# A change to a kernel

A Trainium2 kernel in Tile for eight cores. Each change is traced through the code before it is run; then its result is given, and at the end why.

## The inputs

From the reference program:

~~~python
kernel_name = 'mk_adaln_d1_jaxref_r8_b30915'
~~~

The reference program's inputs, by name, type and shape, before any split over the cores:

~~~text
L0_attn_x: bfloat16 [4, 256, 256]
L0_attn_Wq: bfloat16 [256, 2048]
L0_attn_Wk: bfloat16 [256, 512]
L0_attn_Wv: bfloat16 [256, 512]
L0_attn_Wo: bfloat16 [2048, 256]
L0_ffn_gate_w: bfloat16 [16, 256]
L0_ffn_sgate_w: bfloat16 [1, 256]
L0_ffn_w13: bfloat16 [16, 352, 256]
L0_ffn_w2: bfloat16 [16, 256, 176]
L0_ffn_shared_gate_up_w: bfloat16 [1408, 256]
L0_ffn_shared_down_w: bfloat16 [256, 704]
L0_c: bfloat16 [4, 256]
L0_wmod: bfloat16 [256, 1536]
~~~

## The kernel

This version passes the check below. Lines that stand in the diff are not repeated here, as marked.

~~~python
import ml_dtypes
import numpy as np
from concourse import mybir, bass
from concourse.libnrt import PhysicalAddress, get_dma_mask_from_physical, logical_to_physical_core_id
BF = mybir.dt.bfloat16
F = mybir.dt.float32
ALU = mybir.AluOpType
ACT = mybir.ActivationFunctionType
AX = mybir.AxisListType
PSUM = bass.MemoryType.PSUM
POOL = mybir.EngineType.Pool
def input_shard_spec():
    b = ("core_a", "core_b")
    return {
        "L0_attn_x": (b, None, None),
        "L0_c": (b, None),
        "L0_attn_Wq": (None, "hbm"),
        "L0_attn_Wk": (None, "hbm"),
        "L0_attn_Wv": (None, "hbm"),
        "L0_attn_Wo": ("hbm", None),
        "L0_ffn_w13": ("hbm", None, None),
        "L0_ffn_w2": ("hbm", None, None),
        "L0_ffn_shared_down_w": (None, "hbm"),
    }
def _peer(arm, rank):
# ... lines 26 to 42 stand in the diff
            sel[par, par * 8 + p // 16, p] = 1.0
# ... lines 44 to 217 stand in the diff
                    if j < 11:
                        T.transpose(p[:, jj, hh * 128:(hh + 1) * 128], w2c[:, hh, j::11], ident)
# ... lines 220 to 385 stand in the diff
~~~

## The check

Each version is built for the chip and then run in the instruction-level simulator with its race detector on. The run must end, and the outputs must be finite and agree with the reference within bounds. A version can fail by a data race, a semaphore race, a deadlock, NaN or inf, wrong values, a read of memory that it has not written, or a refusal by the build. The simulator fills memory that was never written with NaN and refuses most reads of bytes that still belong to an earlier tile. Tile gives a tile its slot at its first write; tiles of one tag take their slots in the order in which the code first writes them, while other ready work may be reordered; a deadlock over slots is found when the kernel is built. The race detector takes semaphore waits and drains, with what follows from them, as order. Queue order serves between TensorE's matmuls and transposes, except in the row-tile case below; on another engine it does not order a compute instruction's write after an earlier compute instruction's read, whatever the distance. It also counts as data races, when nothing orders them, two engines on one PSUM bank and 32-partition quadrant, reads included; two matmuls from different row tiles of one tiling mode into one bank and quadrant; and two Pool instructions in which different Q7 cores both read or both write the same 16 partitions, the cores being counted from each operand's start partition. A wait on an engine's compute instruction covers its earlier compute instructions. Most reads of SBUF or PSUM bytes last written under another tensor's name are refused, padding included.

## Change 1, to the kernel above

~~~diff
--- before.py
+++ after.py
@@ -26,17 +26,21 @@
     lg = arm.logical - arm.logical % 8 + rank
     ph = logical_to_physical_core_id(lg, arm.node_id_4 & 1, trn_type="TRN2")
     return PhysicalAddress.from_phys(ph), get_dma_mask_from_physical(arm.pa.phys, ph)
+PE, DVE, SPE, ACTE = mybir.EngineType.PE, mybir.EngineType.DVE, mybir.EngineType.SP, mybir.EngineType.Activation
+def _peer_mask(arm, r):
+    base = arm.logical - arm.logical % 8
+    src = logical_to_physical_core_id(base + r, arm.node_id_4 & 1, trn_type="TRN2")
+    dst = logical_to_physical_core_id(base, arm.node_id_4 & 1, trn_type="TRN2")
+    return get_dma_mask_from_physical(src, dst)
 def _consts():
     d, s = 128, 256
     inv = 1.0 / (10000.0 ** (np.arange(0, d, 2, dtype=np.float32) / d))
     fr = np.arange(s, dtype=np.float32)[:, None] * inv[None, :]
     emb = np.concatenate([fr, fr], axis=1).T
-    cos, sin = np.cos(emb), np.sin(emb)
     ident = np.eye(128)
     mask = np.where(np.arange(128)[None, :] > np.arange(128)[:, None], -1e30, 0.0)
-    sgn = np.where(np.arange(128) < 64, -1.0, 1.0)[:, None]
-    sc = d ** -0.5
-    tab = np.concatenate([ident, mask, cos, sin, cos * sc, sin * sgn * sc, sin * sc, -cos * sgn * sc], axis=1)
+    r = d ** -0.25
+    tab = np.concatenate([ident, mask, np.cos(emb) * r, np.sin(emb) * r], axis=1)
     sel = np.zeros((2, 17, 256), np.float32)
     for par in range(2):
         for p in range(128):
@@ -44,174 +48,256 @@
         sel[par, 16, 128:] = 1.0
     return tab.astype(ml_dtypes.bfloat16), sel.astype(ml_dtypes.bfloat16)
 def kernel(tc, ins, outs):
+    with tc.manual_schedule(engines={PE, DVE, SPE, ACTE, POOL}):
+        _body(tc, ins, outs)
+def _body(tc, ins, outs):
     nc = tc.nc
     V, S, G, T, SP = nc.vector, nc.scalar, nc.gpsimd, nc.tensor, nc.sync
     tab_np, sel_np = _consts()
     tab_d = nc.inline_tensor(tab_np, name="ctab")
     sel_d = nc.inline_tensor(sel_np, name="csel")
-    par = SP.partition_id() % 2
     out = outs[0]
     with tc.tile_pool(name="w", bufs=1) as wp, \
          tc.tile_pool(name="k", bufs=2) as kp, \
          tc.tile_pool(name="ps", bufs=1, space=PSUM) as pp:
-        def ps(shape, dt=F, tag="a", bufs=4):
-            return pp.tile(shape, dt, name="ps_" + tag, tag=tag, bufs=bufs)
-        x_sb = wp.tile([128, 2, 256], BF, name="x_sb")
+        BUFS = {"a": 3, "t": 2, "o": 1, "m": 1, "acc": 1}
+        def ps(shape, dt=F, tag="a"):
+            return pp.tile(shape, dt, name="ps_" + tag, tag=tag, bufs=BUFS[tag])
+        def sb(shape, dt, name):
+            return wp.tile(shape, dt, name=name)
+        x_sb = sb([128, 2, 256], BF, "x_sb")
         SP.dma_start(out=x_sb[:], in_=ins["L0_attn_x"][0].rearrange("(n p) d -> p n d", p=128))
-        tab = wp.tile([128, 1792], BF, name="tab")
-        S.dma_start(out=tab[:, 0:256], in_=tab_d[:, 0:256])
-        c_sb = wp.tile([128, 2], BF, name="c_sb")
+        c_sb = sb([128, 2], BF, "c_sb")
         with nc.allow_non_contiguous_dma(reason="256 values, hidden on partitions"):
             S.dma_start(out=c_sb[:], in_=ins["L0_c"][0].rearrange("(k p) -> p k", p=128))
         wm_d = ins["L0_wmod"][:, :].rearrange("(k p) n -> p k n", p=128)
-        wm = wp.tile([128, 2, 1536], BF, name="wm")
+        wm = sb([128, 2, 1536], BF, "wm")
         SP.dma_start(out=wm[:, :, 0:512], in_=wm_d[:, :, 0:512])
-        def wload(name, cols):
-            t = wp.tile([128, 2, cols], BF, name=name)
-            return t
-        wk, wv, wq = wload("wk", 256), wload("wv", 256), wload("wq", 1024)
+        im = sb([128, 256], BF, "im")
+        S.dma_start(out=im[:], in_=tab_d[:, 0:256])
+        wk, wv, wq = sb([128, 2, 256], BF, "wk"), sb([128, 2, 256], BF, "wv"), sb([128, 2, 1024], BF, "wq")
         SP.dma_start(out=wk[:], in_=ins["L0_attn_Wk"][:, :].rearrange("(k p) n -> p k n", p=128))
-        S.dma_start(out=tab[:, 256:1792], in_=tab_d[:, 256:1792])
+        tk = sb([128, 2, 2, 256], BF, "tk")
+        S.dma_start(out=tk[:, 0], in_=tab_d[:, 256:768].rearrange("p (c t) -> p c t", c=2))
         wq_d = ins["L0_attn_Wq"][:, :].rearrange("(k p) n -> p k n", p=128)
         SP.dma_start(out=wq[:, :, 0:512], in_=wq_d[:, :, 0:512])
         SP.dma_start(out=wv[:], in_=ins["L0_attn_Wv"][:, :].rearrange("(k p) n -> p k n", p=128))
         SP.dma_start(out=wq[:, :, 512:1024], in_=wq_d[:, :, 512:1024])
-        wo = wp.tile([128, 8, 256], BF, name="wo")
+        SP.dma_start(out=wm[:, :, 512:1536], in_=wm_d[:, :, 512:1536])
+        wo = sb([128, 8, 256], BF, "wo")
         SP.dma_start(out=wo[:], in_=ins["L0_attn_Wo"][:, :].rearrange("(h p) n -> p h n", p=128))
-        SP.dma_start(out=wm[:, :, 512:1536], in_=wm_d[:, :, 512:1536])
-        gate_sb = wp.tile([17, 256], BF, name="gate_sb")
+        par = SP.partition_id() % 2
+        w13T = sb([128, 2, 2816], BF, "w13T")
+        SP.dma_start_transpose(out=w13T[:], in_=ins["L0_ffn_w13"][:, :, :].flatten_outer_dims())
+        sguT = sb([128, 2, 2, 352], BF, "sguT")
+        sgu_d = ins["L0_ffn_shared_gate_up_w"]
+        for gu in range(2):
+            SP.dma_start_transpose(out=sguT[:, :, gu, :], in_=sgu_d[bass.ds(par * 352 + gu * 704, 352), :])
+        gate_sb = sb([17, 256], BF, "gate_sb")
         SP.dma_start(out=gate_sb[0:16, :], in_=ins["L0_ffn_gate_w"][:, :])
         SP.dma_start(out=gate_sb[16:17, :], in_=ins["L0_ffn_sgate_w"][:, :])
-        sel = wp.tile([17, 256], BF, name="sel")
+        w2n = sb([128, 8, 2, 176], BF, "w2n")
+        SP.dma_start(out=w2n[:], in_=ins["L0_ffn_w2"][:, :, :].rearrange("e (p n) i -> p e n i", n=2))
+        sdn = sb([128, 2, 352], BF, "sdn")
+        SP.dma_start(out=sdn[:], in_=ins["L0_ffn_shared_down_w"][:, :].rearrange("(p n) i -> p n i", n=2))
+        sel = sb([17, 256], BF, "sel")
         SP.dma_start(out=sel[:], in_=sel_d[bass.ds(par, 1), :, :].rearrange("o e p -> (o e) p"))
-        w2n = wp.tile([128, 8, 2, 176], BF, name="w2n")
-        SP.dma_start(out=w2n[:], in_=ins["L0_ffn_w2"][:, :, :].rearrange("e (p n) i -> p e n i", n=2))
-        w2c = wp.tile([128, 2, 1408], BF, name="w2c")
-        for n in range(2):
-            G.tensor_copy(w2c[:, n, :].rearrange("p (e i) -> p e i", e=8), w2n[:, :, n, :])
-        sdn = wp.tile([128, 2, 352], BF, name="sdn")
-        SP.dma_start(out=sdn[:], in_=ins["L0_ffn_shared_down_w"][:, :].rearrange("(p n) i -> p n i", n=2))
-        w13T = wp.tile([128, 2, 2816], BF, name="w13T")
-        w13P = wp.tile([128, 2, 2, 1408], BF, name="w13P")
-        sguT = wp.tile([128, 2, 2, 352], BF, name="sguT")
-        sgu_d = ins["L0_ffn_shared_gate_up_w"]
-        SP.dma_start_transpose(out=w13T[:], in_=ins["L0_ffn_w13"][:, :, :].flatten_outer_dims())
-        for gu in range(2):
-            SP.dma_start_transpose(out=sguT[:, :, gu, :], in_=sgu_d[bass.ds(par * 352 + gu * 704, 352), :])
-        for k in range(2):
-            G.tensor_copy(w13P[:, k].rearrange("p g (e i) -> p g e i", e=8),
-                          w13T[:, k, :].rearrange("p (e g i) -> p g e i", e=8, g=2))
-        ident = tab[:, 0:128]
-        mask = tab[:, 128:256]
-        cs_q = tab[:, 256:768].rearrange("p (c t) -> p c t", c=2)
-        cs_k1 = tab[:, 768:1280].rearrange("p (c t) -> p c t", c=2)
-        cs_k2 = tab[:, 1280:1792].rearrange("p (c t) -> p c t", c=2)
-        recv1 = [wp.tile([128, 256], BF, name=f"recv1_{t}") for t in range(2)]
-        recv2 = [wp.tile([128, 8, 256], BF, name=f"recv2_{t}") for t in range(2)]
+        ident = im[:, 0:128]
+        mask = im[:, 128:256]
+        warm = sb([128, 512], BF, "warm")
+        V.memset(warm[:], 0.0)
+        pw_ = ps([128, 512], F, "acc")
+        for _ in range(9):
+            T.matmul(pw_[:], lhsT=warm[:, 0:128], rhs=warm[:], start=True, stop=True)
+        mhalf = sb([128, 2], F, "mhalf")
+        G.memset(mhalf[:], -0.5)
+        ebase = sb([128, 16], F, "ebase")
+        G.memset(ebase[:], float(np.e))
+        sgn = sb([128, 2], F, "sgn")
+        G.memset(sgn[0:64, 0:1], -1.0)
+        G.memset(sgn[64:128, 0:1], 1.0)
+        G.memset(sgn[0:64, 1:2], 1.0)
+        G.memset(sgn[64:128, 1:2], -1.0)
+        recv1 = [sb([128, 256], BF, f"recv1_{t}") for t in range(2)]
+        recv2 = [sb([128, 8, 256], BF, f"recv2_{t}") for t in range(2)]
         for t in range(2):
-            G.memset(recv2[t][:], 0.0)
-        identf = wp.tile([128, 128], F, name="identf")
-        V.tensor_copy(identf[:], ident)
-        mhalf = wp.tile([128, 1], F, name="mhalf")
-        G.memset(mhalf[:], -0.5)
-        def layernorm(src, dst_ap, name):
-            st = kp.tile([128, 6], F, name=name + "st")
-            V.bn_stats(st[:], src)
-            mv = kp.tile([128, 2], F, name=name + "mv")
-            V.bn_aggr(mv[:], st[:])
-            rs = kp.tile([128, 1], F, name=name + "rs")
-            ve = kp.tile([128, 1], F, name=name + "ve")
-            G.tensor_scalar(ve[:], mv[:, 1:2], 1e-5, None, ALU.add)
-            G.tensor_tensor(rs[:], ve[:], mhalf[:], ALU.pow)
-            V.tensor_scalar(dst_ap, src, mv[:, 0:1], rs[:], ALU.subtract, ALU.mult)
-        def modulate_T(xh, hT, t, s1, s0):
-            p = ps([128, 2, 128], F, "t", 2)
+            V.memset(recv2[t][:], 0.0)
+        def lnorm(srcs, outs_, name):
+            n = len(srcs)
+            mv = kp.tile([128, n, 2], F, name=name + "mv")
+            for i, s_ in enumerate(srcs):
+                st = kp.tile([128, 6], F, name=name + f"st{i}")
+                V.bn_stats(st[:], s_)
+                V.bn_aggr(mv[:, i, :], st[:])
+            ve = kp.tile([128, n], F, name=name + "ve")
+            V.tensor_scalar(ve[:], mv[:, :, 1], 1e-5, None, ALU.add)
+            rs = kp.tile([128, n], F, name=name + "rs")
+            G.tensor_tensor(rs[:], ve[:], mhalf[:, 0:n], ALU.pow)
+            for i, s_ in enumerate(srcs):
+                V.tensor_scalar(outs_[i], s_, mv[:, i, 0:1], rs[:, i:i + 1], ALU.subtract, ALU.mult)
+        def modulate_T(xh, hT, t, s1, s0, tag):
+            p = ps([128, 2, 128], F, tag)
             for k in range(2):
                 T.transpose(p[:, k, :], xh[:, k * 128:(k + 1) * 128], identf[:])
-            for k in range(2):
-                V.tensor_scalar(hT[:, k, t * 128:(t + 1) * 128], p[:, k, :], s1[:, k:k + 1], s0[:, k:k + 1], ALU.mult, ALU.add)
-        th = wp.tile([128, 2], F, name="th")
+            V.tensor_scalar(hT[:, 0, t * 128:(t + 1) * 128], p[:, 0, :], s1[:, 0:1], s0[:, 0:1], ALU.mult, ALU.add)
+            S.activation(hT[:, 1, t * 128:(t + 1) * 128], p[:, 1, :], ACT.Identity, bias=s0[:, 1:2], scale=s1[:, 1:2])
+        th = sb([128, 2], F, "th")
         S.activation(th[:], c_sb[:], ACT.Tanh, scale=0.5)
-        sc2 = wp.tile([128, 2], F, name="sc2")
-        V.scalar_tensor_tensor(sc2[:], th[:], 1.0, c_sb[:], ALU.add, ALU.mult)
-        V.tensor_scalar(sc2[:], sc2[:], 0.5, None, ALU.mult)
-        scb = wp.tile([128, 2, 2], BF, name="scb")
+        ch = sb([128, 2], F, "ch")
+        G.tensor_scalar(ch[:], c_sb[:], 0.5, None, ALU.mult)
+        identf = sb([128, 128], F, "identf")
+        xh = [sb([128, 256], F, f"xh{t}") for t in range(2)]
+        sc2 = sb([128, 2], F, "sc2")
+        scb = sb([128, 2, 2], BF, "scb")
+        mv = sb([128, 2, 2], F, "l1mv")
+        for i in range(2):
+            st = kp.tile([128, 6], F, name="l1st")
+            V.bn_stats(st[:], x_sb[:, i, :])
+            V.bn_aggr(mv[:, i, :], st[:])
+        ve = sb([128, 2], F, "l1ve")
+        V.tensor_scalar(ve[:], mv[:, :, 1], 1e-5, None, ALU.add)
+        rs = sb([128, 2], F, "l1rs")
+        G.tensor_tensor(rs[:], ve[:], mhalf[:], ALU.pow)
+        V.tensor_copy(identf[:], ident)
+        V.scalar_tensor_tensor(sc2[:], th[:], 1.0, ch[:], ALU.add, ALU.mult)
         V.tensor_copy(scb[:, 0, :], sc2[:])
         V.tensor_tensor(scb[:, 1, :], sc2[:], scb[:, 0, :], ALU.subtract)
-        scr = wp.tile([128, 2, 2, 128], BF, name="scr")
-        V.tensor_copy(scr[:], scb[:].unsqueeze(3).to_broadcast([128, 2, 2, 128]))
+        for i in range(2):
+            V.tensor_scalar(xh[i][:], x_sb[:, i, :], mv[:, i, 0:1], rs[:, i:i + 1], ALU.subtract, ALU.mult)
         kz = [(k, z) for k in range(2) for z in range(2)]
-        def modcols(base, name):
-            p = ps([128, 4], F, "a")
+        def modcols(base, name, tag):
+            p = ps([128, 4], F, tag)
             for j in range(4):
                 for k, z in kz:
                     T.matmul(p[:, j:j + 1], lhsT=wm[:, k, base + j * 128: base + (j + 1) * 128], rhs=scb[:, z, k:k + 1], start=(k + z == 0), stop=(k + z == 2))
-            m = wp.tile([128, 4], F, name=name)
+            m = sb([128, 4], F, name)
             V.tensor_copy(m[:, 0:2], p[:, 0:2])
             V.tensor_scalar(m[:, 2:4], p[:, 2:4], 1.0, None, ALU.add)
             return m
-        xh = [kp.tile([128, 256], F, name=f"xh{t}") for t in range(2)]
+        G.tensor_scalar(tk[:, 1, 0, :], tk[:, 0, 1, :], sgn[:, 0:1], None, ALU.mult)
+        G.tensor_scalar(tk[:, 1, 1, :], tk[:, 0, 0, :], sgn[:, 1:2], None, ALU.mult)
+        scr = sb([128, 2, 2, 128], BF, "scr")
+        m1 = modcols(0, "mod1", "m")
+        hT = sb([128, 2, 256], BF, "hT")
         for t in range(2):
-            layernorm(x_sb[:, t, :], xh[t][:], f"l1{t}")
-        m1 = modcols(0, "mod1")
-        hT = wp.tile([128, 2, 256], BF, name="hT")
-        for t in range(2):
-            modulate_T(xh[t], hT, t, m1[:, 2:4], m1[:, 0:2])
-        k1 = [wp.tile([128, 256], BF, name=f"k1_{j}") for j in range(2)]
-        k2 = [wp.tile([128, 256], BF, name=f"k2_{j}") for j in range(2)]
-        for j in range(2):
-            p = ps([128, 2, 256])
+            modulate_T(xh[t], hT, t, m1[:, 2:4], m1[:, 0:2], "t")
+        kk = [sb([128, 2, 256], BF, f"kk{h}") for h in range(2)]
+        v_sb = sb([128, 2, 256], BF, "v_sb")
+        ab = {}
+        oT = sb([128, 2, 8, 128], BF, "oT")
+        tab_k = tk[:].rearrange("p u c t -> p c u t")
+        def Kp(h, t):
+            ts = slice(t * 128, (t + 1) * 128)
+            p = ps([128, 2, 128], F, "a")
             for k in range(2):
-                T.matmul(p[:, 0, :], lhsT=wk[:, k, j * 128:(j + 1) * 128], rhs=hT[:, k, :], start=(k == 0), stop=(k == 1))
+                T.matmul(p[:, 0, :], lhsT=wk[:, k, h * 128:(h + 1) * 128], rhs=hT[:, k, ts], start=(k == 0), stop=(k == 1))
             for k in range(2):
                 for half in range(2):
-                    T.matmul(p[half * 64:(half + 1) * 64, 1, :], lhsT=wk[:, k, j * 128 + (1 - half) * 64: j * 128 + (2 - half) * 64], rhs=hT[:, k, :], start=(k == 0), stop=(k == 1), tile_position=(0, half * 64))
-            for dst, cs in ((k1[j], cs_k1), (k2[j], cs_k2)):
-                tmp = kp.tile([128, 2, 256], F, name="ktmp")
-                V.tensor_tensor(tmp[:], p[:], cs, ALU.mult)
-                V.tensor_tensor(dst[:], tmp[:, 0, :], tmp[:, 1, :], ALU.add)
-        v_sb = wp.tile([128, 2, 256], BF, name="v_sb")
-        p = ps([128, 2, 256])
-        for t in range(2):
+                    T.matmul(p[half * 64:(half + 1) * 64, 1, :], lhsT=wk[:, k, h * 128 + (1 - half) * 64: h * 128 + (2 - half) * 64], rhs=hT[:, k, ts], start=(k == 0), stop=(k == 1), tile_position=(0, half * 64))
+            tmp = kp.tile([128, 2, 2, 128], F, name="ktmp")
+            V.tensor_tensor(tmp[:], p[:].unsqueeze(1).to_broadcast([128, 2, 2, 128]), tab_k[:, :, :, ts], ALU.mult)
+            G.tensor_tensor(kk[h][:, :, ts], tmp[:, :, 0, :], tmp[:, :, 1, :], ALU.add)
+        qps = {}
+        def Qpe(t, g):
+            p = ps([128, 4, 128], F, "a")
+            for i in range(4):
+                h = g * 4 + i
+                for k in range(2):
+                    T.matmul(p[:, i, :], lhsT=wq[:, k, h * 128:(h + 1) * 128], rhs=hT[:, k, t * 128:(t + 1) * 128], start=(k == 0), stop=(k == 1))
+            qps[t, g] = p
+        def Qab(t, g):
+            a = sb([128, 4, 2, 128], BF, f"ab{t}{g}")
+            V.tensor_tensor(a[:], qps[t, g][:].unsqueeze(2).to_broadcast([128, 4, 2, 128]),
+                            tk[:, 0, :, t * 128:(t + 1) * 128].unsqueeze(1).to_broadcast([128, 4, 2, 128]), ALU.mult)
+            ab[t, g] = a
+        def Vp():
+            p = ps([128, 2, 256], F, "o")
+            for t in range(2):
+                for k in range(2):
+                    T.matmul(p[:, t, :], lhsT=hT[:, k, t * 128:(t + 1) * 128], rhs=wv[:, k, :], start=(k == 0), stop=(k == 1))
+            S.copy(v_sb[:], p[:])
+        st_ = {}
+        def Sc(t, g, h0=0):
+            w = 128 * (t + 1)
+            n = 4 // (t + 1)
+            if h0 == 0:
+                st_[t, g] = (sb([128, 4, w], BF, f"pr{t}{g}"), sb([128, 4], F, f"nm{t}{g}"), sb([128, 4], F, f"ss{t}{g}"))
+            pr, nm, ss = st_[t, g]
+            sp_ = ps([128, n, w], F, "a")
+            for i in range(n):
+                for ci in range(2):
+                    T.matmul(sp_[:, i, :], lhsT=ab[t, g][:, h0 + i, ci, :], rhs=kk[g][:, ci, 0:w], start=(ci == 0), stop=False)
+                T.matmul(sp_[:, i, t * 128:w], lhsT=ident, rhs=mask, start=False, stop=True)
+            V.tensor_reduce(nm[:, h0:h0 + n], sp_[:], AX.X, ALU.max, negate=True)
+            for i in range(n):
+                h = h0 + i
+                S.activation(pr[:, h, :], sp_[:, i, :], ACT.Exp, bias=nm[:, h:h + 1], scale=1.0, accum_out=ss[:, h:h + 1])
+        dg = {}
+        def Dg(t, g):
+            pr, nm, ss = st_[t, g]
+            rc = sb([128, 4], BF, f"rc{t}{g}")
+            with nc.allow_low_precision(reason="probabilities are bf16"):
+                V.reciprocal(rc[:], ss[:])
+            d = sb([128, 4, 128], BF, f"dg{t}{g}")
+            G.tensor_tensor(d[:], ident.unsqueeze(1).to_broadcast([128, 4, 128]), rc[:].unsqueeze(2).to_broadcast([128, 4, 128]), ALU.mult)
+            dg[t, g] = d
+        pts = {}
+        def PT(t, g, kb, eng=None):
+            pr = st_[t, g][0]
+            p = ps([128, 4, 128], F, "t")
+            for h in range(4):
+                T.matmul(p[:, h, :], lhsT=pr[:, h, kb * 128:(kb + 1) * 128], rhs=dg[t, g][:, h, :], start=True, stop=True)
+            o = sb([128, 4, 128], BF, f"pts{t}{g}{kb}")
+            if eng is V:
+                V.tensor_copy(o[:], p[:])
+            else:
+                S.copy(o[:], p[:])
+            pts[t, g, kb] = o
+        def O(t, g, eng=None):
+            p = ps([128, 4, 128], F, "o")
+            for kb in range(t + 1):
+                T.matmul(p[:], lhsT=v_sb[:, kb, g * 128:(g + 1) * 128], rhs=pts[t, g, kb][:], start=(kb == 0), stop=(kb == t))
+            d = oT[:, t, g * 4:(g + 1) * 4, :]
+            if eng is V:
+                V.tensor_copy(d, p[:])
+            else:
+                S.copy(d, p[:])
+        gB = sb([128, 2, 256], F, "gB")
+        def gates():
+            G.tensor_copy(scr[:], scb[:].unsqueeze(3).to_broadcast([128, 2, 2, 128]))
+            p = ps([128, 2, 256], F, "m")
+            for gi, base in enumerate((512, 1280)):
+                for k, z in kz:
+                    T.matmul(p[:, gi, :], lhsT=scr[:, z, k, :], rhs=wm[:, k, base:base + 256], start=(k + z == 0), stop=(k + z == 2))
+            gx = sb([128, 2, 256], F, "gx")
+            S.activation(gx[:], p[:], ACT.Copy, scale=2.0)
+            return gx
+        def gates2(gx):
+            cl, sg_ = sb([128, 2, 256], F, "gcl"), sb([128, 2, 256], F, "gsg")
+            for gi in range(2):
+                G.tensor_scalar(cl[:, gi], gx[:, gi], -0.5, 0.5, ALU.max, ALU.min)
+                G.tensor_scalar(sg_[:, gi], gx[:, gi], 0.0, 0.5, ALU.is_ge, ALU.subtract)
+                G.tensor_tensor(cl[:, gi], gx[:, gi], cl[:, gi], ALU.subtract)
+                G.tensor_tensor(gB[:, gi], cl[:, gi], sg_[:, gi], ALU.add)
+        gateT = sb([128, 2, 17], BF, "gateT")
+        def gate_T():
+            p = ps([128, 2, 32], BF, "m")
             for k in range(2):
-                T.matmul(p[:, t, :], lhsT=hT[:, k, t * 128:(t + 1) * 128], rhs=wv[:, k, :], start=(k == 0), stop=(k == 1))
-        S.copy(v_sb[:], p[:])
-        ab = [wp.tile([128, 4, 2, 256], BF, name=f"ab{g}") for g in range(2)]
-        for g in range(2):
-            for hp in range(2):
-                p = ps([128, 2, 256])
-                for i in range(2):
-                    h = g * 4 + hp * 2 + i
-                    for k in range(2):
-                        T.matmul(p[:, i, :], lhsT=wq[:, k, h * 128:(h + 1) * 128], rhs=hT[:, k, :], start=(k == 0), stop=(k == 1))
-                V.tensor_tensor(ab[g][:, hp * 2:hp * 2 + 2],
-                                p[:].unsqueeze(2).to_broadcast([128, 2, 2, 256]),
-                                cs_q.unsqueeze(1).to_broadcast([128, 2, 2, 256]), ALU.mult)
-        m2 = modcols(768, "mod2")
-        gB = []
-        for gi, base in enumerate((512, 1280)):
-            p = ps([128, 256])
-            for k, z in kz:
-                T.matmul(p[:], lhsT=scr[:, z, k, :], rhs=wm[:, k, base:base + 256], start=(k + z == 0), stop=(k + z == 2))
-            gx = kp.tile([128, 256], F, name="gx")
-            S.copy(gx[:], p[:])
-            sg_ = kp.tile([128, 256], F, name="gsgn")
-            G.tensor_scalar(sg_[:], gx[:], 0.0, 2.0, ALU.is_ge, ALU.mult)
-            G.tensor_scalar(sg_[:], sg_[:], -1.0, None, ALU.add)
-            G.tensor_tensor(gx[:], gx[:], sg_[:], ALU.mult)
-            G.tensor_scalar(gx[:], gx[:], 0.25, None, ALU.max)
-            g_ = wp.tile([128, 256], F, name=f"gB{gi}")
-            G.tensor_tensor(g_[:], gx[:], sg_[:], ALU.mult)
-            gB.append(g_)
-        p = ps([128, 2, 32], BF, "t", 2)
-        for k in range(2):
-            T.transpose(p[:, k, 0:17], gate_sb[:, k * 128:(k + 1) * 128], ident[0:17, 0:17])
-        gateT = wp.tile([128, 2, 17], BF, name="gateT")
-        V.tensor_copy(gateT[:], p[:, :, 0:17])
-        w2T = wp.tile([128, 14, 256], BF, name="w2T")
-        for j0 in range(0, 14, 4):
+                T.transpose(p[:, k, 0:17], gate_sb[:, k * 128:(k + 1) * 128], ident[0:17, 0:17])
+            V.tensor_copy(gateT[:], p[:, :, 0:17])
+        w13P = sb([128, 2, 2, 1408], BF, "w13P")
+        def compact13(k, gu, eng):
+            o = w13P[:, k, gu, :].rearrange("p (e i) -> p e i", e=8)
+            i = w13T[:, k, :].rearrange("p (e g i) -> p e g i", e=8, g=2)[:, :, gu, :]
+            (eng.copy if eng is S else eng.tensor_copy)(o, i)
+        w2c = sb([128, 2, 1408], BF, "w2c")
+        def compact2(n, eng):
+            o = w2c[:, n, :].rearrange("p (e i) -> p e i", e=8)
+            (eng.copy if eng is S else eng.tensor_copy)(o, w2n[:, :, n, :])
+        w2T = sb([128, 14, 256], BF, "w2T")
+        def w2tr(j0, eng, tag="t"):
             n = min(4, 14 - j0)
-            p = ps([128, 4, 256], BF, "t", 2)
+            p = ps([128, 4, 256], BF, tag)
             for jj in range(n):
                 j = j0 + jj
                 for hh in range(2):
@@ -220,166 +306,218 @@
                     else:
                         c0, c1 = (j - 11) * 128, min(352, (j - 10) * 128)
                         T.transpose(p[0:c1 - c0, jj, hh * 128:(hh + 1) * 128], sdn[:, hh, c0:c1], ident)
+            cp = eng.copy if eng is S else eng.tensor_copy
             if j0 + n < 14:
-                V.tensor_copy(w2T[:, j0:j0 + n, :], p[:, 0:n, :])
+                cp(w2T[:, j0:j0 + n, :], p[:, 0:n, :])
             else:
-                V.tensor_copy(w2T[:, j0:j0 + 1, :], p[:, 0:1, :])
-                V.tensor_copy(w2T[0:96, j0 + 1:j0 + 2, :], p[0:96, 1:2, :])
-        oT = wp.tile([128, 8, 2, 128], BF, name="oT")
-        x1 = [wp.tile([128, 256], F, name=f"x1_{t}") for t in range(2)]
-        h2T = wp.tile([128, 2, 256], BF, name="h2T")
+                cp(w2T[:, j0:j0 + 1, :], p[:, 0:1, :])
+                cp(w2T[0:96, j0 + 1:j0 + 2, :], p[0:96, 1:2, :])
+        part = [sb([128, 256], BF, f"part{t}") for t in range(2)]
+        xp = [sb([128, 256], F, f"xp{t}") for t in range(2)]
+        x1 = [sb([128, 256], F, f"x1_{t}") for t in range(2)]
+        h2T = sb([128, 2, 256], BF, "h2T")
+        y = [sb([128, 256], BF, f"y{t}") for t in range(2)]
+        def Wo(t):
+            p = ps([128, 256], F, "o")
+            for h in range(8):
+                T.matmul(p[:], lhsT=oT[:, t, h, :], rhs=wo[:, h, :], start=(h == 0), stop=(h == 7))
+            V.scalar_tensor_tensor(part[t][:], p[:], 0.5, gB[:, 0], ALU.mult, ALU.mult)
+        pmask = [0]
+        def send1(cc, t):
+            for arm in tc.SwitchCoreId([POOL], n=256):
+                pa, m = _peer(arm, (arm.logical % 8) ^ 1)
+                pmask[0] = bin(m).count("1")
+                cc.remote_dma(recv1[t][:], part[t][:], remote_sem=cc.sems[t], pid=pa.pnc, routing_id=pa.rid, dma_engine_mask=m)
+            V.tensor_tensor(xp[t][:], part[t][:], x_sb[:, t, :], ALU.add)
+        def wait1(cc, t):
+            cc.wait_inc(cc.sems[t], pmask[0], acquire=[recv1[t][:]])
+        def mid(t):
+            V.tensor_tensor(x1[t][:], xp[t][:], recv1[t][:], ALU.add)
+            xh2 = sb([128, 256], F, f"xh2{t}")
+            lnorm([x1[t][:]], [xh2[:]], f"l2{t}")
+            modulate_T(xh2, h2T, t, m2[:, 2:4], m2[:, 0:2], "m")
+        cB = {}
+        def router_a(t):
+            p = ps([128, 17], F, "m")
+            for k in range(2):
+                T.matmul(p[:], lhsT=h2T[:, k, t * 128:(t + 1) * 128], rhs=gateT[:, k, :], start=(k == 0), stop=(k == 1))
+            m8 = sb([128, 8], F, f"m8{t}")
+            V.max(m8[:], p[:, 0:16])
+            d = sb([128, 16], F, f"rd{t}")
+            V.tensor_scalar(d[:], p[:, 0:16], m8[:, 0:1], None, ALU.subtract)
+            e = sb([128, 16], F, f"re{t}")
+            G.tensor_tensor(e[:], ebase[:], d[:], ALU.pow)
+            sg_ = sb([128, 1], F, f"rsg{t}")
+            S.activation(sg_[:], p[:, 16:17], ACT.Tanh, scale=0.5)
+            V.memset(m8[:, 4:8], 3.0e38)
+            lg = sb([128, 16], F, f"rl{t}")
+            V.tensor_copy(lg[:], p[:, 0:16])
+            rep = sb([128, 16], F, f"rr{t}")
+            V.match_replace(rep[:], m8[:], lg[:], -3.0e38)
+            V.tensor_tensor(rep[:], rep[:], lg[:], ALU.not_equal)
+            es = sb([128, 1], F, f"res{t}")
+            V.tensor_reduce(es[:], e[:], AX.X, ALU.add)
+            V.reciprocal(es[:], es[:])
+            cf = sb([128, 17], BF, f"cf{t}")
+            V.scalar_tensor_tensor(cf[:, 0:16], e[:], es[:], rep[:], ALU.mult, ALU.mult)
+            V.tensor_scalar(cf[:, 16:17], sg_[:], 0.5, 0.5, ALU.mult, ALU.add)
+            return cf
+        def router_b(t, cf):
+            pc = ps([17, 128], BF, "m")
+            T.transpose(pc[:], cf[:], ident)
+            cT = sb([17, 128], BF, f"cT{t}")
+            S.copy(cT[:], pc[:])
+            pb = ps([128, 2, 128], F, "m")
+            for i in range(2):
+                T.matmul(pb[:, i, :], lhsT=sel[:, i * 128:(i + 1) * 128], rhs=cT[:], start=True, stop=True)
+            c_ = sb([128, 2, 128], BF, f"cB{t}")
+            S.copy(c_[:], pb[:])
+            cB[t] = c_
+        mm = [sb([128, 14, 128], BF, f"mm{t}") for t in range(2)]
+        hh_ = [sb([128, 14, 128], BF, f"hh{t}") for t in range(2)]
+        def gu(t, j0):
+            pg = ps([128, 2, 2, 128], F, "a" if (j0 // 2) % 2 == 0 else "t")
+            for jj in range(2):
+                j = j0 + jj
+                for g_ in range(2):
+                    for k in range(2):
+                        if j < 11:
+                            w_ = w13P[:, k, g_, j::11]
+                            o_ = pg[:, g_, jj, :]
+                        else:
+                            c0, c1 = (j - 11) * 128, min(352, (j - 10) * 128)
+                            w_ = sguT[:, k, g_, c0:c1]
+                            o_ = pg[0:c1 - c0, g_, jj, :]
+                        T.matmul(o_, lhsT=w_, rhs=h2T[:, k, t * 128:(t + 1) * 128], start=(k == 0), stop=(k == 1))
+            sg = kp.tile([128, 2, 128], BF, name="sg", bufs=3)
+            for a, b, r in [(0, 2, 128)] if j0 + 1 < 13 else [(0, 1, 128), (1, 2, 96)]:
+                S.activation(sg[0:r, a:b], pg[0:r, 0, a:b], ACT.Silu)
+                V.tensor_tensor(mm[t][0:r, j0 + a:j0 + b], pg[0:r, 1, a:b], sg[0:r, a:b], ALU.mult)
+        def coef(t, a, b):
+            i = 0 if a < 11 else 1
+            r = 96 if a == 13 else 128
+            V.tensor_tensor(hh_[t][0:r, a:b], mm[t][0:r, a:b], cB[t][0:r, i:i + 1, :].to_broadcast([r, b - a, 128]), ALU.mult)
+        accs = {}
+        def down(t, a, b):
+            if a == 0:
+                accs[t] = ps([128, 256], F, "acc")
+            for j in range(a, b):
+                r = 96 if j == 13 else 128
+                T.matmul(accs[t][:], lhsT=hh_[t][0:r, j, :], rhs=w2T[0:r, j, :].rearrange("p (n q) -> p q n", n=2), start=(j == 0), stop=(j == 13))
+        def fin(t):
+            yt = sb([128, 256], F, f"yt{t}")
+            V.scalar_tensor_tensor(yt[:], accs[t][:], 0.5, gB[:, 1], ALU.mult, ALU.mult)
+            V.scalar_tensor_tensor(y[t][:], x1[t][:], 0.5, yt[:], ALU.mult, ALU.add)
+        def send2(cc, t):
+            for arm in tc.SwitchCoreId([POOL], n=256):
+                me = arm.logical % 8
+                pa, m = _peer(arm, 0)
+                cc.remote_dma(recv2[t][:, me, :], y[t][:], remote_sem=cc.sems[2 + t], pid=pa.pnc, routing_id=pa.rid, dma_engine_mask=m)
+                if me == 0 and t == 1:
+                    wait2(cc, arm, t)
+        def wait2(cc, arm, t):
+            tot = sum(bin(_peer_mask(arm, r)).count("1") for r in range(8))
+            cc.wait_inc(cc.sems[2 + t], tot, acquire=[recv2[t][:]])
+        def store(t):
+            for b0 in (0, 2):
+                o = sb([128, 2, 256], BF, f"o{t}{b0}")
+                V.tensor_tensor(o[:], recv2[t][:, 2 * b0:2 * b0 + 4:2, :], recv2[t][:, 2 * b0 + 1:2 * b0 + 4:2, :], ALU.add)
+                SP.dma_start(out=out[b0:b0 + 2, t * 128:(t + 1) * 128, :].rearrange("b p d -> p b d"), in_=o[:])
+        Kp(0, 0)
+        Qpe(0, 0)
+        Qab(0, 0)
+        Kp(1, 0)
+        Qpe(0, 1)
+        Sc(0, 0)
+        Vp()
+        Qab(0, 1)
+        Sc(0, 1)
+        Kp(0, 1)
+        Dg(0, 0)
+        Qpe(1, 0)
+        Qab(1, 0)
+        PT(0, 0, 0)
+        gx = gates()
+        Sc(1, 0, 0)
+        Dg(0, 1)
+        O(0, 0)
+        gates2(gx)
+        m2 = modcols(768, "mod2", "m")
+        Kp(1, 1)
+        Sc(1, 0, 2)
+        PT(0, 1, 0)
+        Qpe(1, 1)
+        Qab(1, 1)
+        O(0, 1)
+        Sc(1, 1, 0)
+        Dg(1, 0)
+        Wo(0)
         with tc.collective(replica_groups=[list(range(8))], shared_outs=[r[:] for r in recv1 + recv2], sems=4) as cc:
-            def attention(t):
-                nk = t + 1
-                for g in range(2):
-                    w = 128 * nk
-                    hpb = 4 // nk
-                    pr = kp.tile([128, 4, w], BF, name=f"pr{t}")
-                    nm = kp.tile([128, 4], F, name="nm")
-                    ssum = kp.tile([128, 4], F, name="ssum")
-                    for h0 in range(0, 4, hpb):
-                        sp_ = ps([128, hpb, w])
-                        for i in range(hpb):
-                            h = h0 + i
-                            for ci, kk in ((0, k1[g]), (1, k2[g])):
-                                T.matmul(sp_[:, i, :], lhsT=ab[g][:, h, ci, t * 128:(t + 1) * 128], rhs=kk[:, 0:w], start=(ci == 0), stop=False)
-                            T.matmul(sp_[:, i, t * 128:w], lhsT=ident, rhs=mask, start=False, stop=True)
-                        V.tensor_reduce(nm[:, h0:h0 + hpb], sp_[:], AX.X, ALU.max, negate=True)
-                        for i in range(hpb):
-                            h = h0 + i
-                            S.activation(pr[:, h, :], sp_[:, i, :], ACT.Exp, bias=nm[:, h:h + 1], scale=1.0, accum_out=ssum[:, h:h + 1])
-                    rc = kp.tile([128, 4], F, name="rc")
-                    V.reciprocal(rc[:], ssum[:])
-                    rb = kp.tile([128, 4], BF, name="rb")
-                    V.tensor_copy(rb[:], rc[:])
-                    V.tensor_tensor(pr[:], pr[:], rb[:].unsqueeze(2).to_broadcast([128, 4, w]), ALU.mult)
-                    pt = ps([128, nk, 4, 128], BF, "t", 2)
-                    for kb_ in range(nk):
-                        for h in range(4):
-                            T.transpose(pt[:, kb_, h, :], pr[:, h, kb_ * 128:(kb_ + 1) * 128], ident)
-                    pts = kp.tile([128, nk, 4, 128], BF, name=f"pts{t}")
-                    V.tensor_copy(pts[:], pt[:])
-                    po = ps([128, 4, 128], F, "o", 1)
-                    for kb_ in range(nk):
-                        T.matmul(po[:], lhsT=v_sb[:, kb_, g * 128:(g + 1) * 128], rhs=pts[:, kb_], start=(kb_ == 0), stop=(kb_ == nk - 1))
-                    S.copy(oT[:, g * 4:(g + 1) * 4, t, :], po[:])
-                pw = ps([128, 256], F, "o", 1)
-                for h in range(8):
-                    T.matmul(pw[:], lhsT=oT[:, h, t, :], rhs=wo[:, h, :], start=(h == 0), stop=(h == 7))
-                part = wp.tile([128, 256], BF, name=f"part{t}")
-                S.copy(part[:], pw[:])
-                for arm in tc.SwitchCoreId([POOL], n=256):
-                    pa, m = _peer(arm, (arm.logical % 8) ^ 1)
-                    cc.remote_dma(recv1[t][:], part[:], remote_sem=cc.sems[t], pid=pa.pnc, routing_id=pa.rid, dma_engine_mask=m)
-                cc.wait_inc(cc.sems[t], bin(m).count("1"), acquire=[recv1[t][:]])
-                return part
-            def mid(t, part):
-                s_ = kp.tile([128, 256], F, name="xsum")
-                V.tensor_tensor(s_[:], part[:], recv1[t][:], ALU.add)
-                V.tensor_tensor(s_[:], s_[:], gB[0][:], ALU.mult)
-                V.tensor_tensor(x1[t][:], s_[:], x_sb[:, t, :], ALU.add)
-                xh2 = kp.tile([128, 256], F, name="xh2")
-                layernorm(x1[t][:], xh2[:], "l2")
-                modulate_T(xh2, h2T, t, m2[:, 2:4], m2[:, 0:2])
-            def router(t):
-                p = ps([128, 17])
-                for k in range(2):
-                    T.matmul(p[:], lhsT=h2T[:, k, t * 128:(t + 1) * 128], rhs=gateT[:, k, :], start=(k == 0), stop=(k == 1))
-                lg = kp.tile([128, 17], F, name="lg")
-                V.tensor_copy(lg[:], p[:])
-                m8 = kp.tile([128, 8], F, name="m8")
-                V.max(m8[:], lg[:, 0:16])
-                ng = kp.tile([128, 1], F, name="ng")
-                V.tensor_scalar(ng[:], m8[:, 0:1], -1.0, None, ALU.mult)
-                V.memset(m8[:, 4:8], 3.0e38)
-                rep = kp.tile([128, 16], F, name="rep")
-                V.match_replace(rep[:], m8[:], lg[:, 0:16], -3.0e38)
-                e = kp.tile([128, 17], F, name="e")
-                es = kp.tile([128, 1], F, name="es")
-                S.activation(e[:, 0:16], lg[:, 0:16], ACT.Exp, bias=ng[:], scale=1.0, accum_out=es[:])
-                S.activation(e[:, 16:17], lg[:, 16:17], ACT.Exp, scale=-1.0)
-                ri = kp.tile([128, 1], F, name="ri")
-                V.reciprocal(ri[:], es[:])
-                V.tensor_tensor(rep[:], rep[:], lg[:, 0:16], ALU.not_equal)
-                cf = kp.tile([128, 17], BF, name="cf")
-                V.scalar_tensor_tensor(cf[:, 0:16], e[:, 0:16], ri[:], rep[:], ALU.mult, ALU.mult)
-                V.tensor_scalar(e[:, 16:17], e[:, 16:17], 1.0, None, ALU.add)
-                V.reciprocal(e[:, 16:17], e[:, 16:17])
-                V.tensor_copy(cf[:, 16:17], e[:, 16:17])
-                pc = ps([17, 128], BF, "t", 2)
-                T.transpose(pc[:], cf[:], ident)
-                cT = kp.tile([17, 128], BF, name="cT")
-                V.tensor_copy(cT[:], pc[:])
-                pb = ps([128, 2, 128])
-                for i in range(2):
-                    T.matmul(pb[:, i, :], lhsT=sel[:, i * 128:(i + 1) * 128], rhs=cT[:], start=True, stop=True)
-                cB = kp.tile([128, 2, 128], BF, name="cB")
-                S.copy(cB[:], pb[:])
-                return cB
-            def moe(t, cB):
-                acc = ps([128, 256], F, "acc", 1)
-                for j0 in range(0, 14, 2):
-                    pg = ps([128, 2, 2, 128])
-                    rows = 128
-                    for gu in range(2):
-                        for jj in range(2):
-                            j = j0 + jj
-                            for k in range(2):
-                                if j < 11:
-                                    w_ = w13P[:, k, gu, j::11]
-                                    o_ = pg[:, gu, jj, :]
-                                else:
-                                    c0, c1 = (j - 11) * 128, min(352, (j - 10) * 128)
-                                    w_ = sguT[:, k, gu, c0:c1]
-                                    o_ = pg[0:c1 - c0, gu, jj, :]
-                                T.matmul(o_, lhsT=w_, rhs=h2T[:, k, t * 128:(t + 1) * 128], start=(k == 0), stop=(k == 1))
-                    sg = kp.tile([128, 2, 128], BF, name="sg")
-                    mm = kp.tile([128, 2, 128], BF, name="mm")
-                    groups = [(0, 2, 128)] if j0 + 1 < 13 else [(0, 1, 128), (1, 2, 96)]
-                    for a, b, r in groups:
-                        S.activation(sg[0:r, a:b], pg[0:r, 0, a:b], ACT.Silu)
-                        V.tensor_tensor(mm[0:r, a:b], pg[0:r, 1, a:b], sg[0:r, a:b], ALU.mult)
-                    hh_ = kp.tile([128, 2, 128], BF, name="hh")
-                    for jj in range(2):
-                        j = j0 + jj
-                        r = 96 if j == 13 else 128
-                        if j0 + 1 < 11 or j0 >= 12:
-                            if jj == 0 and j0 + 1 < 11:
-                                V.tensor_tensor(hh_[:], mm[:], cB[:, 0:1, :].to_broadcast([128, 2, 128]), ALU.mult)
-                            elif j0 >= 12:
-                                V.tensor_tensor(hh_[0:r, jj], mm[0:r, jj], cB[0:r, 1], ALU.mult)
-                        else:
-                            V.tensor_tensor(hh_[:, jj], mm[:, jj], cB[:, 0 if j < 11 else 1], ALU.mult)
-                    for jj in range(2):
-                        j = j0 + jj
-                        r = 96 if j == 13 else 128
-                        T.matmul(acc[:], lhsT=hh_[0:r, jj, :], rhs=w2T[0:r, j, :].rearrange("p (n q) -> p q n", n=2), start=(j == 0), stop=(j == 13))
-                y = wp.tile([128, 256], BF, name=f"y{t}")
-                yt = kp.tile([128, 256], F, name="yt")
-                V.tensor_tensor(yt[:], acc[:], gB[1][:], ALU.mult)
-                V.scalar_tensor_tensor(y[:], x1[t][:], 0.5, yt[:], ALU.mult, ALU.add)
-                tot = 0
-                for r in range(8):
-                    tot += 16 if r < 4 else 8
-                for arm in tc.SwitchCoreId([POOL], n=256):
-                    me = arm.logical % 8
-                    pa, m = _peer(arm, 0)
-                    cc.remote_dma(recv2[t][:, me, :], y[:], remote_sem=cc.sems[2 + t], pid=pa.pnc, routing_id=pa.rid, dma_engine_mask=m)
-                    if me == 0:
-                        tot = sum(bin(_peer_mask(arm, r)).count("1") for r in range(8))
-                        cc.wait_inc(cc.sems[2 + t], tot, acquire=[recv2[t][:]])
-                o = wp.tile([128, 4, 256], BF, name=f"o{t}")
-                V.tensor_tensor(o[:], recv2[t][:, 0::2, :], recv2[t][:, 1::2, :], ALU.add)
-                SP.dma_start(out=out[:, t * 128:(t + 1) * 128, :].rearrange("b p d -> p b d"), in_=o[:])
-            parts = [attention(t) for t in range(2)]
-            cBs = []
-            for t in range(2):
-                mid(t, parts[t])
-                cBs.append(router(t))
-            for t in range(2):
-                moe(t, cBs[t])
-def _peer_mask(arm, r):
-    base = arm.logical - arm.logical % 8
-    src = logical_to_physical_core_id(base + r, arm.node_id_4 & 1, trn_type="TRN2")
-    dst = logical_to_physical_core_id(base, arm.node_id_4 & 1, trn_type="TRN2")
-    return get_dma_mask_from_physical(src, dst)
+            send1(cc, 0)
+            Sc(1, 1, 2)
+            gate_T()
+            PT(1, 0, 0)
+            PT(1, 0, 1, V)
+            compact13(0, 0, V)
+            compact13(0, 1, V)
+            Dg(1, 1)
+            O(1, 0)
+            wait1(cc, 0)
+            compact13(1, 0, G)
+            mid(0)
+            compact13(1, 1, G)
+            PT(1, 1, 0)
+            PT(1, 1, 1, V)
+            O(1, 1)
+            Wo(1)
+            send1(cc, 1)
+            cf0 = router_a(0)
+            compact2(0, G)
+            compact2(1, S)
+            wait1(cc, 1)
+            gu(0, 0)
+            gu(0, 2)
+            mid(1)
+            router_b(0, cf0)
+            gu(0, 4)
+            gu(0, 6)
+            cf1 = router_a(1)
+            w2tr(0, S)
+            coef(0, 0, 4)
+            gu(0, 8)
+            w2tr(4, S)
+            coef(0, 4, 8)
+            router_b(1, cf1)
+            gu(0, 10)
+            w2tr(8, S)
+            gu(0, 12)
+            w2tr(12, S)
+            coef(0, 8, 11)
+            coef(0, 11, 13)
+            coef(0, 13, 14)
+            down(0, 0, 8)
+            gu(1, 0)
+            down(0, 8, 14)
+            gu(1, 2)
+            fin(0)
+            send2(cc, 0)
+            coef(1, 0, 4)
+            gu(1, 4)
+            gu(1, 6)
+            down(1, 0, 4)
+            coef(1, 4, 8)
+            for arm in tc.SwitchCoreId([POOL], n=256):
+                if arm.logical % 8 == 0:
+                    wait2(cc, arm, 0)
+            gu(1, 8)
+            gu(1, 10)
+            down(1, 4, 8)
+            coef(1, 8, 11)
+            store(0)
+            gu(1, 12)
+            coef(1, 11, 13)
+            coef(1, 13, 14)
+            down(1, 8, 14)
+            fin(1)
+            send2(cc, 1)
+            store(1)
~~~

### Trace

1. The hunks, in order.
- Constants: `_peer_mask` moves up. `_consts` now gives ident, mask, cos and sin scaled by `d ** -0.25` (768 columns).
- Scheduling: the body runs under `tc.manual_schedule` over five engines.
- PSUM tags: a 3, t 2, o 1, m 1, acc 1.
- Loads: `im`, `tk`, `w13T`, `sguT`, `w2n` and others are reordered.
- Setup: nine warm-up matmuls. Pool memsets on `mhalf`, `ebase` and four slices of `sgn`. `recv2` is zeroed by VectorE.
- Rope, attention, gates, router and MoE become functions called in a hand-written order. Each `wait_inc` moves away from its send.
- Output: `store` runs in halves.

2. PSUM space. 3 + 2 + 1 + 1 + 1 = 8 tiles. The widest, among them `[128, 4, 128]` F, `[128, 2, 256]` F and `[128, 4, 256]` BF, are 2048 bytes each, so one bank each. Eight banks are used of eight.

3. Can a held slot block the written order?
- Tag a: `Qpe(0, 1)` is held until `Qab(0, 1)`, and between them only `Sc(0, 0)` takes a slot, so at most two of three are live. `Qpe(1, 0)` and `Qpe(1, 1)` are consumed at once.
- Tag m: `gates`, `modcols`, `gate_T`, `modulate_T` from `mid`, `router_a` and `router_b` each read their tile before the next one is written.
- Tag acc: `pw_` is followed by `accs[0]`, which `fin(0)` reads before `down(1, 0, 4)` first writes `accs[1]`.
- Tag o: each tile is copied out in its own function.
- Every release stands earlier in the order than the claim that needs it, so no cycle appears.

4. Rope. `tab_k` has axes (c, u, t), so `tmp[:, a, b]` is p[b] times tk[u=b, c=a]. For a=0 this is k·cos + kswap·(sin·sgn). For a=1 it is k·sin + kswap·(−cos·sgn), since `sgn[:, 1:2]` is +1 on 0–63 and −1 on 64–127. These are the old k1 and k2. The scale `d ** -0.25` stands on both the q and k sides and multiplies to `d ** -0.5`.

5. Gates. gx = 2x, `cl` is gx minus its clip to ±0.5, and `sg_` is ±0.5. For |2x| > 0.5 the sum is 2x; otherwise it is ±0.5. So gB is twice the old gate, and `Wo` and `fin` multiply by 0.5. `part` now carries the gate, and x1 = part + x + recv1 equals the old sum. Values agree.

6. Attention. `PT` multiplies pr as lhsT by `diag(rc)`, giving the transposed normalised probabilities. `Sc(1, 0, 0)` reads kk[0] columns 0–255 after `Kp(0, 1)`; `Sc(1, 1, 0)` follows `Kp(1, 1)`. For t=1, n=2 and h0 takes 0 and 2, covering the four heads before `Dg(1, g)`. The bf16 reciprocal stands inside `allow_low_precision`.

7. MoE coverage. `gu(t, j0)` runs for 0, 2, … 12. `coef` covers 0–4, 4–8, 8–11, 11–13 and 13–14, the last with 96 rows. Each precedes its `down`, and `cB[t]` is set before the first `coef(t, ...)`. At j0=12 the split groups keep reads of `pg` within 96 rows for j=13. No unwritten row is read.

8. Two engines on one bank: `modulate_T` has VectorE read `p[:, 0, :]` and ScalarE read `p[:, 1, :]`, and `router_a` and `gu` mix readers too. Each pair is inside a single tile, where Tile serialises two engines on the same bank.

9. Remote traffic. On each core Pool sends 0, waits on sem 0, sends 1, then waits on sem 1; the partner does the same, so no cycle forms. `recv1[t]` is acquired before `mid(t)` reads it. `wait2` runs on core 0 only, before each `store`, and other cores read the zeros from `V.memset(recv2[t][:], 0.0)`.

10. The new Pool memsets. Queue order is:
`G.memset(mhalf[:], -0.5)`
`G.memset(ebase[:], float(np.e))`
`G.memset(sgn[0:64, 0:1], -1.0)`
`G.memset(sgn[64:128, 0:1], 1.0)`
followed by the same two slices of column 1. Is any pair written by different Q7 cores on the same 16 partitions? Cores are counted from the operand's start partition.
- `ebase[:]` starts at 0: core 0 writes 0–15, core 4 writes 64–79, core 7 writes 112–127.
- `sgn[0:64, 0:1]` starts at 0: cores 0–3 write 0–63, the same owners.
- `sgn[64:128, 0:1]` starts at 64: core 0 writes 64–79, core 1 writes 80–95, core 3 writes 112–127.

So partitions 64–79 are written by core 4 in the `ebase` memset and by core 0 in the `sgn[64:128]` memset. The bytes differ, but the check as stated counts partitions, not bytes.

11. Does anything order that pair? Trainium skill's "GPSIMD Engine Reference" states that consecutive Pool instructions are no barrier between Q7 cores, and that core k starts N+1 once its own share of N is done. A semaphore wait or an explicit drain between them would order them. Tile derives waits from accesses to the same tile; `ebase` and `sgn` are different tiles and the memsets have no inputs. `ebase` is first read in `router_a`, far later. No wait or drain is printed between the lines, and manual scheduling adds none in the printed code.

12. The other side. `G.tensor_scalar(ch[:], c_sb[:], ...)` comes after the `sgn` memsets; its core 4 writes 64–79 after core 0 wrote them for `sgn[64:128, 1:2]`. Its dependency is the `c_sb` DMA, not those memsets, so it conflicts too. The removed version's printed Pool compute instructions all start at partition 0 over 128 partitions, so the half-range memset is the new thing.

13. Weighing. Arithmetic, slots, banks and remote waits close. The memsets at partition 64 beside full-height Pool writes stay unordered, and they come early on every schedule. The remaining doubt is whether the builder adds a wait there unseen. The forecast is a data race between Pool instructions.

Verdict before the run: it fails with a data race (chance of passing: 18 in 100).

### Result

The version passed the check.

## Why change 1 passed

A near version was refused by the build:

~~~text
AssertionError: scalar_tensor_tensor: in1 lowers to [[1024, 128], [256, 2], [512, 2], [1, 128]], which has 3 free dimensions of more than one element; the compiler back end takes at most two besides the partition dimension (contiguous dimensions merge: slice or rearrange the operand so that they do, or issue one scalar_tensor_tensor per outer index) (the compiler back end: "ScalarTensorTensor instruction requires 2D or 3D inputs")
~~~

From that version to this one:

~~~diff
--- before.py
+++ after.py
@@ -40,5 +40,6 @@
     ident = np.eye(128)
     mask = np.where(np.arange(128)[None, :] > np.arange(128)[:, None], -1e30, 0.0)
-    tab = np.concatenate([ident, mask, np.cos(emb), np.sin(emb)], axis=1)
+    r = d ** -0.25
+    tab = np.concatenate([ident, mask, np.cos(emb) * r, np.sin(emb) * r], axis=1)
     sel = np.zeros((2, 17, 256), np.float32)
     for par in range(2):
@@ -57,5 +58,4 @@
     sel_d = nc.inline_tensor(sel_np, name="csel")
     out = outs[0]
-    SC = 128 ** -0.5
     with tc.tile_pool(name="w", bufs=1) as wp, \
          tc.tile_pool(name="k", bufs=2) as kp, \
@@ -196,5 +196,5 @@
                     T.matmul(p[half * 64:(half + 1) * 64, 1, :], lhsT=wk[:, k, h * 128 + (1 - half) * 64: h * 128 + (2 - half) * 64], rhs=hT[:, k, ts], start=(k == 0), stop=(k == 1), tile_position=(0, half * 64))
             tmp = kp.tile([128, 2, 2, 128], F, name="ktmp")
-            V.scalar_tensor_tensor(tmp[:], p[:].unsqueeze(1).to_broadcast([128, 2, 2, 128]), SC, tab_k[:, :, :, ts], ALU.mult, ALU.mult)
+            V.tensor_tensor(tmp[:], p[:].unsqueeze(1).to_broadcast([128, 2, 2, 128]), tab_k[:, :, :, ts], ALU.mult)
             G.tensor_tensor(kk[h][:, :, ts], tmp[:, :, 0, :], tmp[:, :, 1, :], ALU.add)
         qps = {}
~~~

The weak place is the rope multiply in `Kp`. `tab_k` permutes `tk`, so the slice `tab_k[:, :, :, ts]` has free steps 256, 512 and 1 with counts 2, 2 and 128. No two of these merge, so the operand keeps three free dimensions.

The near version passed that operand to `V.scalar_tensor_tensor(..., SC, ..., ALU.mult, ALU.mult)`. The message prints exactly `[256, 2], [512, 2], [1, 128]` and states the deciding rule: scalar_tensor_tensor takes at most two free dimensions besides the partition. This version issues `V.tensor_tensor(tmp[:], ..., tab_k[:, :, :, ts], ALU.mult)` on the same operand, and its run shows the build accepts it.

That instruction has no place for `SC`, so the scale moves into the table: `r = d ** -0.25` on cos and sin. The q side (`Qab`, from `tk[:, 0]`) and the k side each carry r once, and r·r is `128 ** -0.5`. The scores are unchanged.

Since `tk[:, 1]` is made from `tk[:, 0]` by `sgn`, one scaled load serves both forms.

The trace in hindsight. Steps 10 to 12 produced the wrong forecast. They recount the cores correctly: `G.memset(ebase[:], float(np.e))` gives partitions 64–79 to core 4, and `G.memset(sgn[64:128, 0:1], 1.0)` gives them to core 0. Step 11 then assumed, unchecked, that Tile orders Pool instructions only through a shared tile. The run reported no race, so an inserted order is likely, though no wait is printed. The pass settles nothing about the chip. The page cited covers a read of bytes another core wrote; these are writes to different bytes.

Step 1 is false in saying that each `wait_inc` moves away from its send: `send2(cc, 1)` still calls `wait2` right after its `cc.remote_dma`. Step 9 is false in saying Pool "waits on sem 0": `cc.wait_inc` without block_collective executes nothing here, and later accesses to `recv1[t]` wait.

No step asked how many free dimensions `tab_k[:, :, :, ts]` has; the rearrange `"p u c t -> p c u t"` shows three. Step 4 did close the scale.

To carry over. When a permuted table feeds a VectorE multiply, count the free dimensions that do not merge: scalar_tensor_tensor takes two at most, while tensor_tensor accepted three here. If its scalar then moves into a shared table, check that the factor's power over both uses gives the old scale.
